# A change to a kernel

A Trainium2 kernel in raw Bass. Each change is traced through the code before it is run; then its result is given, and at the end why.

## The inputs

From the reference program:

~~~python
kernel_name = 'mk_macaron_d1_jaxref_r8_eb19ef'
_drawn_inputs = setup_inputs
def setup_inputs(seed: int=0):
    np.random.seed(seed)
    _w = jnp.asarray
    def _L0_attn_setup():
        import jax, jax.numpy as jnp
        import numpy as np
        B, T, C, H = (4, 256, 128, 16)
        D = C // H
        SCALE = float(np.sqrt(C / H))
        key = jax.random.key(seed)
        ks = jax.random.split(key, 6)
        s = 0.02
        return {'X': jax.random.normal(ks[0], (B, T, C), dtype=jnp.float32), 'Wq': jax.random.normal(ks[1], (C, C), dtype=jnp.float32) * s, 'Wk': jax.random.normal(ks[2], (C, C), dtype=jnp.float32) * s, 'Wv': jax.random.normal(ks[3], (C, C), dtype=jnp.float32) * s, 'Wo': jax.random.normal(ks[4], (C, C), dtype=jnp.float32) * s, 'bo': jax.random.normal(ks[5], (C,), dtype=jnp.float32) * s}
    _L0_attn_in = _L0_attn_setup()
    def _L0_ffn_setup():
        import jax, jax.numpy as jnp
        import numpy as np
        BLOCK = 16
        _GRID = jnp.array([0.0, 0.5, 1.0, 1.5, 2.0, 3.0, 4.0, 6.0], dtype=jnp.float32)
        _MID = jnp.array([0.25, 0.75, 1.25, 1.75, 2.5, 3.5, 5.0], dtype=jnp.float32)
        def fp4_quant_dequant(x):
            shape = x.shape
            xb = x.reshape(shape[:-1] + (shape[-1] // BLOCK, BLOCK))
            scale = jnp.max(jnp.abs(xb), axis=-1, keepdims=True) / 6.0
            scale = jnp.maximum(scale, jnp.float32(1e-12))
            xn = xb / scale
            idx = jnp.searchsorted(_MID, jnp.abs(xn))
            q = _GRID[idx] * jnp.sign(xn) * scale
            return q.reshape(shape)
        def fp4_linear(x, w):
            xq = fp4_quant_dequant(x)
            wq = fp4_quant_dequant(w)
            return jnp.einsum('bsk,nk->bsn', xq, wq)
        key = jax.random.key(seed)
        k1, k2, k3, k4 = jax.random.split(key, 4)
        H, I = (128, 352)
        x = jax.random.normal(k1, (4, 512, H), dtype=jnp.float32)
        w_gate = jax.random.normal(k2, (I, H), dtype=jnp.float32) * 0.02
        w_up = jax.random.normal(k3, (I, H), dtype=jnp.float32) * 0.02
        w_down = jax.random.normal(k4, (H, I), dtype=jnp.float32) * 0.02
        return {'x': x, 'w_gate': w_gate, 'w_up': w_up, 'w_down': w_down}
    _L0_ffn_in = _L0_ffn_setup()
    _d = {'L0_attn_X': _L0_attn_in['X'], 'L0_attn_Wq': _L0_attn_in['Wq'], 'L0_attn_Wk': _L0_attn_in['Wk'], 'L0_attn_Wv': _L0_attn_in['Wv'], 'L0_attn_Wo': _L0_attn_in['Wo'], 'L0_attn_bo': _L0_attn_in['bo'], 'L0_ffn_w_gate': _L0_ffn_in['w_gate'], 'L0_ffn_w_up': _L0_ffn_in['w_up'], 'L0_ffn_w_down': _L0_ffn_in['w_down']}
    _x0 = _d['L0_attn_X']
    _d['L0_attn_X'] = jax.random.normal(jax.random.fold_in(jax.random.key(seed), 1), (16, 256, 128), dtype=_x0.dtype)
    del _x0
    return _d
def setup_inputs(seed=0):
    import zlib
    import numpy as np
    out = dict(_drawn_inputs(seed))
    spreads = {}
    factors = {'L0_attn_Wq': 8.0,
     'L0_attn_Wk': 8.0,
     'L0_attn_Wv': 7.223,
     'L0_attn_Wo': 7.073,
     'L0_ffn_w_gate': 5.66,
     'L0_ffn_w_up': 5.501,
     'L0_ffn_w_down': 5.522}
    for name, (base, spread) in spreads.items():
        noise = np.random.default_rng([zlib.crc32(name.encode()), seed]).standard_normal(out[name].shape)
        drawn = base * np.exp(spread * noise) if base else spread * noise
        out[name] = jnp.asarray(drawn.astype(out[name].dtype))
    for name, factor in factors.items():
        out[name] = (out[name] * factor).astype(out[name].dtype)
    return out
~~~

## The kernel

This version passes the check below. Parts that the changes do not touch are left out, as marked.

~~~python
from contextlib import ExitStack
import numpy as np
import concourse.bass as bass
from concourse import mybir
F32 = mybir.dt.float32
BF16 = mybir.dt.bfloat16
I16 = mybir.dt.int16
ALU = mybir.AluOpType
ACT = mybir.ActivationFunctionType
AX_X = mybir.AxisListType.X
P = 128
T = 256
NT = T // P
H = 16
D = 8
BLOCK = 16
HG = 4
GROUPS = H // HG
# ... lines 19 to 25 stand in the diff
ROWS = SROWS + MASK_ROWS
VW = 32
SLOT = VW // 2
PAIRS = GROUPS // 2
EPS = 1e-5
SCALE_MIN = 1e-12
BELOW_ONE = float(np.float32(1.0) - np.float32(2.0) ** -24)
EXP_BITS = 0x4080
MAGIC_MUL, MAGIC_ADD = 48.0, 80.0
QSTEPS = 8
QEXPS = 6
NORMED = 4
FFN_LAG = {step: lag for lag, steps in enumerate((
    "lnS",
    "lnV lnN",
    "xq xr",
    "xT gu0 h0 gu1 h1",
    "hq hr",
    "",
    "hT0 hT1 dn0 dn1",
)) for step in steps.split()}
FFN_ORDER = "hT0 xT hT1 lnV xq gu0 lnS hq gu1 dn0 xr h0 hr h1 lnN dn1".split()
FFN2_ORDER = "hT0 xT hT1 xq gu0 lnN hq hs gu1 dn0 xr h0 xa hr h1 dn1".split()
FFN2_LAG = {"xa": 0, "hs": FFN_LAG["hr"]}
FFN2_LAG.update({step: max(0, lag - 1) for step, lag in FFN_LAG.items() if step not in ("lnS", "lnV")})
AMAX_AHEAD = 5
WHOLE_BEFORE = 2
FFN_UNROLL = 2
ALONE = FFN_LAG["hq"] - FFN_LAG["xq"]
LAST_ORDER = "hT0 dn0 hT1 dn1".split()
HALF_STEPS = 9
ATT_LAG = {step: lag for lag, steps in enumerate((
    "lnS lnA lnE",
    "lnN bias xT xTc qk c1 split c2",
    "third stack v",
    "",
    "S0 S1 S2 S3 S4 S5 S6 S7 S8 S9 S10 S11",
    "nmS nm ST0 ST1 ST2 ST3 ST4",
    "ST5 ST6 ST7 ST8 ST9 ST10 ST11 AV0 AV1 AV2 AV3 oc0 oc1",
    "oT0 oT1 n0 n1 yT yTc wo wa sS sA sE",
)) for step in steps.split()}
ATT_ORDER = """
nmS ST5 S0 oT0 third  ST6 n0 S1  ST7 nm lnN S2 stack  ST8 S3 oT1 n1 AV0 AV1 bias
ST9 oc0 xT S4  ST10 xTc lnS S5 yT  yTc ST11 lnA S6  ST0 lnE S7 wo qk c1
ST1 wa S8  ST2 split S9 AV2 AV3  ST3 c2 oc1 sS S10 v  ST4 sA S11 sE
""".split()
ATT_UNROLL = 4
PART_TURNS = 2
# ... lines 74 to 79 stand in the diff
NM_BUSY = {0: 8, 1: 5}
FFN_TURN = " ".join(f"f.{step}" for step in FFN_ORDER)
WARM = """
f.hT0 f.xT lnN f.hT1 f.xq f.gu0 xT xTc f.lnV f.gu1 qk c1 third f.hq f.h0 f.h1 lnS lnA split lnE f.xr f.lnS f.dn0 f.hr f.lnN f.dn1 v c2 stack
"""
FIRST_SCORES = """
third f.hT0 f.xT lnN f.hT1 f.xq f.gu0 xT xTc f.gu1 qk c1 f.dn0 f.dn1 f.hq f.h0 f.h1 split f.hr f.xr v c2 stack
"""
FIRST_REST = "f.hT0 f.hT1 f.dn0 f.dn1 f.hq f.hr"
REST_TRANSPOSES = "f.hT0 f.hT1 f.dn0 f.dn1"
REST_SCORES = "S0 S1 S2 lnS S3 f.hT0 S4 lnA S5 f.hT1 S6 lnE S7 f.dn0 S8 f.dn1 S9 S10 S11"
FULL = " ".join(ATT_ORDER)
FFN_TO_ATT = [(13, None, FFN_TURN), (14, 0, WARM), (15, 1, WARM), (16, 2, WARM), (17, 3, WARM), (18, 4, FIRST_SCORES),
              (19, None, FIRST_REST), (20, None, REST_TRANSPOSES), (21, 4, REST_SCORES), (None, 1, "bias"), (None, 2, "bias"),
              (None, 3, "bias"), (None, 4, "bias"), (None, 5, FULL), (None, 6, FULL), (None, 7, FULL)]
LAST_PROBS = "nmS ST5 oT0 n0  ST6 nm f.xq  ST7 oT1  ST8  ST9 n1  ST10  ST11 AV0 yT f.xr"
LAST_RESIDUAL = "f.lnN f.xa  ST0  ST1 AV1 oc0 yTc  ST2 AV2  ST3  ST4 AV3 wo f.xq oc1 wa sS sA sE"
LAST_VALUES = """
ST5  ST6 f.xT  ST7 oT0 n0  ST8  ST9 AV0  ST10  ST11 f.xr f.gu0 AV1 f.gu1 oT1 n1 oc0 yT yTc AV2 AV3 f.h0 wo f.h1 wa oc1
"""
SECOND_GATES = "f.xT f.xq f.gu0 oT0 f.gu1 f.hq n0 f.xr f.h0 f.h1 f.hr f.lnN f.xa"
THIRD_GATES = "f.hs f.xT f.xq f.gu0 oT1 f.gu1 f.hq n1"
THIRD_PRODUCTS = "f.xr f.h0 f.h1 f.hr f.lnN f.xa yT"
FOURTH_GATES = "f.hs f.hT0 f.xT f.hT1 f.xq f.gu0 yTc f.gu1 wo f.dn0 f.hq wa"
FOURTH_PRODUCTS = "f.xr f.h0 sS f.h1 sA sE f.lnN f.xa f.hr f.dn1"
ATT_TO_FFN = [(0, 16, FULL.replace("ST4", "f.lnN f.xa ST4")), (1, 17, FULL.replace("ST4", "f.lnN f.xa ST4")), (None, 18, FULL), (None, 19, FULL),
              (1, 20, LAST_PROBS), (2, 20, LAST_RESIDUAL), (2, 21, LAST_VALUES), (3, 22, SECOND_GATES),
              (4, 22, THIRD_GATES), (None, 21, "sS sA sE"), (4, 22, THIRD_PRODUCTS), (5, 22, FOURTH_GATES), (5, 22, FOURTH_PRODUCTS)]
VECTOR_COPIES = {"oc0": (14, 15), "oc1": (14,), "yTc": (13, 14), "f.xT": (0,)}
WOVEN_THIRDS = 3
# ... lines 110 to 113 left out
ATT_BANK = {"oT0": "at0", "oT1": "at0", "yT": "at0", "wo": "at0", "nm": "at1", "xT": "at1", "qk": "at1", "v": "at1"}
# ... lines 115 to 117 left out
SERIES = {k: (k, 0, 1) for k in ("xT", "qk", "v", "nm", "yT", "wo")}
# ... lines 119 to 138 left out
def first(b, n):
    return isinstance(b, int) and b < n
# ... lines 141 to 156 left out
def wait_apart(eng, semaphore, n, passed):
    eng.wait_ge(semaphore, n)
    if not isinstance(n, int):
        eng.sem_inc(passed, 1)
# ... lines 161 to 181 left out
def all_phases(eng, ffn1, att, ffn2, last, done=0):
# ... lines 183 to 196 left out
            pipeline, it, step = (ffn, ffn_it, name[2:]) if name.startswith("f.") else (att, att_it, name)
            if it is not None and 0 <= it - pipeline.lag[step] < pipeline.batches:
                assert (pipeline is ffn, it, step) not in woven
                woven.add((pipeline is ffn, it, step))
                pipeline.step(step, it, it)
    for pipeline, n in ((ffn, 0), (att, 1)):
        for it in {turn[n] for turn in turns} - {None}:
            for step, lag in pipeline.lag.items():
                assert (pipeline is ffn, it, step) in woven or not 0 <= it - lag < pipeline.batches, (it, step)
def macaron_kernel(nc, X, Wq, Wk, Wv, Wo, bo, Wg, Wu, Wd, out):
    NB, _, C = X.shape
    I = Wg.shape[0]
    KT = -(-I // P)
    KLAST = I - (KT - 1) * P
    SCALE = 1.0 / float(np.sqrt(C / H))
    LNSTEPS = 2 * NT + 1
    N_STORED = 3
    N_LOADED = 3
    assert C == P == H * D and X.shape[1] == T
    x_dram = X.rearrange("b (j p) c -> p b j c", p=P)
    out_dram = out.rearrange("b (j p) c -> p b j c", p=P)
    ctx = ExitStack()
    with ctx:
        def sb(name, shape, dt=F32, home=ctx):
            return home.enter_context(nc.sbuf_tensor(name, shape, dt))
        def sem(name):
            return ctx.enter_context(nc.semaphore(name))
        x_all = sb("x_all", [P, NB, NT, C])
        ident = sb("ident", [P, P])
# ... lines 226 to 232 stand in the diff
        wqkvo = sb("wqkvo", [P, 4, C])
        wqk = sb("wqk", [P, 2, D, H])
        wguT = sb("wguT", [P, 2, I])
        wdT = sb("wdT", [P, KT, C])
        class QuantBuffers:
            def __init__(self, n, m, turns, home=ctx):
                self.m, self.blocks = m, m // BLOCK
                self.amax, self.inv = (sb(f"{n}_{k}", [P, m // BLOCK], F32, home) for k in ("amax", "inv"))
                self.scale = sb(f"{n}_scale", [P, turns, m // BLOCK], F32, home)
                self.normed = sb(f"{n}_normed", [P, m], F32, home)
                self.odd, self.exps, self.magic, self.sum = (
                    sb(f"{n}_{k}", [P, m], BF16, home) for k in ("odd", "exps", "magic", "sum"))
                self.grid = sb(f"{n}_grid", [P, turns, m], BF16, home)
                self.out = sb(f"{n}_out", [P, turns, m], F32, home)
                self.step = sem(f"{n}_step")
                self.magic_ready = sem(f"{n}_magic_ready")
                self.ready = sem(f"{n}_ready")
        class NormBuffers:
            def __init__(self, n, turns, kept=1):
                self.kept = kept
                self.stats, self.mv = sb(f"{n}_stats", [P, NT, 6]), sb(f"{n}_mv", [P, NT, 2])
                self.var_eps, self.rstd = sb(f"{n}_var_eps", [P, NT]), sb(f"{n}_rstd", [P, kept, NT])
                self.mean_neg = sb(f"{n}_mean_neg", [P, NT])
                if turns:
                    self.out = sb(f"{n}_out", [P, turns, NT * C])
                self.shift = sb(f"{n}_shift", [P, kept, NT])
                self.step = sem(f"{n}_step")
                self.rstd_ready = sem(f"{n}_rstd_ready")
                self.mean_neg_ready = sem(f"{n}_mean_neg_ready")
                self.shift_ready = sem(f"{n}_shift_ready")
                self.out_ready = sem(f"{n}_out_ready")
        wn = 3 * KT * P
        weights_only = ExitStack()
        w_raw = sb("w_raw", [P, wn], home=weights_only)
        wn_gu = 2 * KT * P
        wquant = QuantBuffers("w", wn_gu, 1, weights_only)
        dquant = QuantBuffers("wd", wn - wn_gu, 1, weights_only)
        weights_only.close()
        probs = sb("probs", [P, CHUNKS, 512])
        oT = sb("oT", [P, OT_TURNS, PAIRS, T])
        fln = NormBuffers("fln", 2)
        f_sum, f_squares, f_unused = sb("f_sum", [P, NT]), sb("f_squares", [P, NT]), sb("f_unused", [P, 2 * NT, C], BF16)
        xquant = QuantBuffers("xq", NT * C, 2)
        hquant = QuantBuffers("hq", NT * I, 2)
        f_xT = sb("f_xT", [P, 2, T])
        f_silu = sb("f_silu", [P, NT, I])
        f_h = sb("f_h", [P, NT, I])
        f_hT = sb("f_hT", [P, KT, T])
        aln = NormBuffers("aln", 1)
        gln = NormBuffers("gln", 0, NB)
        a_xT = sb("a_xT", [P, XT_TURNS, T])
        qk_rest = sb("qk_rest", [P, 2 * T])
        qk_parts = sb("qk_parts", [P, PART_TURNS, PARTS, 2 * T], BF16)
# ... lines 286 to 298 stand in the diff
        q_dram = nc.dram_tensor("q_parts", (ATT_UNROLL, PARTS, D, H, T), BF16, kind="Internal").ap()
        k_dram = nc.dram_tensor("k_parts", (ATT_UNROLL, 2 * PARTS - 1, D, H, T), BF16, kind="Internal").ap()
        banks = [ctx.enter_context(nc.psum_tensor(f"bank{i}", [P, 512], F32)) for i in range(8)]
        s0, s1, s2, st0, st1, ot0, at0, at1 = banks
        att_ps = {"s0": s0, "s1": s1, "s2": s2, "st0": st0, "st1": st1, "ot0": ot0, "at0": at0, "at1": at1}
        def ffn_pipeline(base, steps):
            if base:
                return Pipeline(FFN2_ORDER, FFN2_LAG, FFN_UNROLL, NB, steps)
            return Pipeline(FFN_ORDER, FFN_LAG, FFN_UNROLL, NB, steps, FFN1_END)
        class FfnBanks:
            def __init__(self, gate, up, xT, hT, dn):
                self.gate, self.up, self.xT, self.hT, self.dn = gate, up, xT, hT, dn
        ffn1_ps = FfnBanks(gate=(s0, s2), up=(s1, st0), xT=st1, hT=at0, dn=ot0)
        ffn2_ps = FfnBanks(gate=(s0, at1), up=(s1, s2), xT=at1, hT=st0, dn=st1)
        X_CHUNKS = [(0, 2), (2, 6), (6, NB)]
        x_loaded = [sem(f"x_loaded{i}") for i in range(len(X_CHUNKS))]
        w_cleared, w_loaded, wd_loaded, wa_loaded, bias_loaded = (
            sem("w_cleared"), sem("w_loaded"), sem("wd_loaded"), sem("wa_loaded"), sem("bias_loaded"))
        v_cleared = sem("v_cleared")
        wqk_ready, consts, ones_ready, ones_stacked = sem("wqk_ready"), sem("consts"), sem("ones_ready"), sem("ones_stacked")
        mask_q_ready, mask_k_ready, masks_stacked = sem("mask_q_ready"), sem("mask_k_ready"), sem("masks_stacked")
        wT_filled, wT_read = sem("wT_filled"), sem("wT_read")
        h_half_ready, x_amax_ready = sem("h_half_ready"), sem("x_amax_ready")
        f_sum_ready, f_squares_ready, f_var_ready = sem("f_sum_ready"), sem("f_squares_ready"), sem("f_var_ready")
        f_xT_filled, f_xT_read = sem("f_xT_filled"), sem("f_xT_read")
        gu_filled = [sem(f"gu{j}_filled") for j in range(NT)]
        silu_ready = [sem(f"gu{j}_silu_ready") for j in range(NT)]
        h_ready = [sem(f"gu{j}_h_ready") for j in range(NT)]
        hT_filled = [sem(f"hT{j}_filled") for j in range(NT)]
        hT_read = [sem(f"hT{j}_read") for j in range(NT)]
        dn_filled, x_ready = sem("dn_filled"), sem("x_ready")
        series = sorted({name for name, _, _ in SERIES.values()})
        filled = {k: sem(f"{k}_filled") for k in series}
# ... lines 332 to 334 left out
        parts_stored, stacks_loaded, bias_added = sem("parts_stored"), sem("stacks_loaded"), sem("bias_added")
        nm_step, nm_loaded, masked, inv_ready = sem("nm_step"), sem("nm_loaded"), sem("masked"), sem("inv_ready")
        stored = sem("stored")
        last_step, last_ready, last_filled, last_x = sem("last_step"), sem("last_ready"), sem("last_filled"), sem("last_x")
        LAST = NB - 1
        last_dn = (st1, ot0)
        def halved(base, b):
            return base and isinstance(b, int) and b == LAST
        def alone(b):
            return isinstance(b, int) and b + ALONE >= NB
        passed_act = sem("passed_act")
        passed_sp, passed_pool, passed_dve, passed_pe = sem("passed_sp"), sem("passed_pool"), sem("passed_dve"), sem("passed_pe")
        CONSTS = 8
        block = ctx.enter_context(nc.Block())
        @block.sync
        def _(sp):
            def load_x(n):
                lo, hi = X_CHUNKS[n]
                sp.dma_start(x_all[:, lo:hi], x_dram[:, lo:hi]).then_inc(x_loaded[n], 16)
            load_x(0)
            raw = w_raw[:, :].rearrange("p (t c) -> p t c", c=P)
            for n, w in ((0, Wg), (KT, Wu)):
                sp.dma_start(raw[:, n:n + KT - 1, :], w[0:(KT - 1) * P, :].rearrange("(t p) c -> p t c", p=P)).then_inc(w_loaded, 16)
                sp.dma_start(raw[0:KLAST, n + KT - 1, :], w[(KT - 1) * P:I, :]).then_inc(w_loaded, 16)
            load_x(1)
            sp.dma_start(w_raw[:, wn_gu:wn_gu + I], Wd).then_inc(wd_loaded, 16)
            load_x(2)
            for n, w in enumerate((Wq, Wk, Wv, Wo)):
                sp.dma_start(wqkvo[:, n, :], w).then_inc(wa_loaded, 16)
            for j in range(NT):
                sp.dma_start(bias2[:, j, :], bo.rearrange("(o c) -> o c", o=1).to_broadcast([P, C])).then_inc(bias_loaded, 16)
            words = v_stack_words.shape[2]
            sp.wait_ge(consts, 7)
            sp.dma_start(v_stack_words, zeros_bf[:, 0:HG, :].rearrange("p h k -> p (h k)").unsqueeze(1)
# ... lines 369 to 375 stand in the diff
                             rows[:, :].unsqueeze(1).to_broadcast([MASK_ROWS, ATT_UNROLL * H, T])).then_inc(masks_stacked, 16)
            def stack(b, s, it):
                wait_apart(sp, parts3_ready, b + 1, passed_sp)
                if not first(b, 1):
                    wait_apart(sp, stacks_loaded, 16 * N_LOADED * b, passed_sp)
                for parts, first_part, n, lo in ((q_dram, 0, PARTS, 0), (k_dram, 0, PARTS, T), (k_dram, PARTS, PARTS - 1, T)):
                    sp.dma_start(parts[s, first_part:first_part + n].rearrange("i d h t -> (d h) i t"),
                                 qk_parts[:, s % PART_TURNS, 0:n, lo:lo + T]).then_inc(parts_stored, 16)
                wait_apart(sp, parts_stored, 16 * N_STORED * (b + 1), passed_sp)
                if not first(b, ATT_UNROLL):
                    wait_apart(sp, filled["ST"], CHUNKS * (b - ATT_UNROLL + 1), passed_sp)
                part = D * H * T
                for stack, parts, apart in ((q_stack, q_dram[s], 0), (k_stack, k_dram[s], part)):
                    turns = bass.AP(parts.tensor, parts.offset, [[H * T, PARTS * D], [apart, PARTS], [1, H * T]])
# ... lines 390 to 402 stand in the diff
            att.peeled(range(att.end, att.stop))
            with sp.Fori(0, LAST, 1) as b:
                wait_apart(sp, x_ready, b + NB + 1, passed_sp)
                sp.dma_start(out_dram[:, b, :, :], x_all[:, b, :, :]).then_inc(stored, 16)
            for j in range(NT):
                sp.wait_ge(last_x, j + 1)
                sp.dma_start(out_dram[:, LAST, j, :], x_all[:, LAST, j, :]).then_inc(stored, 16)
            sp.wait_ge(stored, 16 * (LAST + NT))
        @block.gpsimd
        def _(pool):
            nc.gpsimd.memset(ones[:, :], 1.0).then_inc(ones_ready, 1)
            nc.gpsimd.memset(half_power[:, :], -0.5).then_inc(consts, 1)
            nc.gpsimd.memset(minus_one[:, :], -1.0).then_inc(consts, 1)
            nc.gpsimd.memset(ident[:, :], 0.0).then_inc(consts, 1)
            nc.gpsimd.memset(ident_bf[:, :], 0.0).then_inc(consts, 1)
            nc.gpsimd.memset(zeros_bf[:, :, :], 0.0).then_inc(consts, 1)
            pool.wait_ge(consts, 5)
            nc.gpsimd.affine_select(out=ident[:, :], in_=ident[:, :], compare_op=ALU.not_equal, fill=1.0,
                                    base=0, pattern=[[-1, P]], channel_multiplier=1).then_inc(consts, 1)
            nc.gpsimd.affine_select(out=ident_bf[:, :], in_=ident_bf[:, :], compare_op=ALU.not_equal, fill=1.0,
                                    base=0, pattern=[[-1, P]], channel_multiplier=1).then_inc(consts, 1)
            def inverse_std(ln, n):
                pool.wait_ge(ln.step, LNSTEPS * (n + 1))
                nc.gpsimd.tensor_tensor(ln.mean_neg[:, :], ln.mv[:, :, 0], minus_one[:, :], ALU.mult).then_inc(ln.mean_neg_ready, 1)
                at = n
                if ln.kept == 1:
                    at = 0
                    if not first(n, 1):
                        pool.wait_ge(ln.out_ready, NT * n)
# ... lines 432 to 435 left out
            def rescale(q, n, s):
                pool.wait_ge(q.step, QSTEPS * (n + 1))
                nc.gpsimd.tensor_tensor(
                    q.out[:, s, :].rearrange("p (n k) -> p n k", k=BLOCK), q.grid[:, s, :].rearrange("p (n k) -> p n k", k=BLOCK),
                    q.scale[:, s, :].unsqueeze(2).to_broadcast([P, q.blocks, BLOCK]), ALU.mult).then_inc(q.ready, 1)
            def rescale_half(j, s, ready):
                n = hquant.blocks // NT
                nc.gpsimd.tensor_tensor(
                    hquant.out[:, s, I * j:I * j + I].rearrange("p (n k) -> p n k", k=BLOCK),
                    hquant.grid[:, s, I * j:I * j + I].rearrange("p (n k) -> p n k", k=BLOCK),
                    hquant.scale[:, s, n * j:n * j + n].unsqueeze(2).to_broadcast([P, n, BLOCK]), ALU.mult).then_inc(ready, 1)
# ... lines 447 to 492 left out
            def third_parts(b, s, it):
# ... lines 494 to 496 left out
                nc.gpsimd.tensor_tensor(qk_parts[:, s % PART_TURNS, 2, :], qk_rest[:, :], qk_parts[:, s % PART_TURNS, 1, :],
                                        ALU.subtract).then_inc(parts3_ready, 1)
# ... lines 499 to 526 left out
            nc.gpsimd.memset(v_slots(0, ATT_UNROLL)[:, :, :, D:D + 1], 1.0).then_inc(consts, 1)
# ... lines 528 to 536 left out
            all_phases(pool, ffn1, Pipeline(ATT_ORDER, ATT_LAG, ATT_UNROLL, NB, pool_steps), ffn2, {}, 4)
        @block.scalar
        def _(act):
# ... lines 540 to 550 left out
            def ffn(base, ps):
# ... lines 552 to 578 left out
                def down(b, s, it):
                    act.wait_ge(dn_filled, b + base + 1)
                    nc.scalar.copy(x_all[:, b, :, :].rearrange("p j c -> p (j c)"), ps.dn[:, 0:NT * C]).then_inc(x_ready, 1)
                def x_copy(b, s, it):
# ... lines 583 to 587 left out
                    nc.scalar.copy(f_xT[:, s, :], ps.xT[:, 0:T]).then_inc(f_xT_read, 1)
# ... lines 589 to 595 left out
                def h_copy(j):
                    def f(b, s, it):
# ... lines 598 to 601 left out
                        nc.scalar.copy(f_hT[:, 0:KT - 1, cols],
                                       ps.hT[:, 0:(KT - 1) * P].rearrange("p (t c) -> p t c", c=P)).then_inc(hT_read[j], 1)
                        nc.scalar.copy(f_hT[0:KLAST, KT - 1, cols], ps.hT[0:KLAST, (KT - 1) * P:KT * P]).then_inc(hT_read[j], 1)
# ... lines 605 to 610 left out
                    steps.update({f"gu{j}": gate_silu(j), f"hT{j}": h_copy(j)})
                return ffn_pipeline(base, steps)
            def wait_filled(step, b):
                k, n = count(step, b)
                act.wait_ge(filled[k], n)
                return att_ps[ATT_BANK[step]], taken[k]
            def a_norm(b, s, it):
                norm_apply(aln, aln, 0, b, b, (filled["xT"], b) if not first(b, 1) else None)
            def a_x_copy(b, s, it):
                ps, done = wait_filled("xT", b)
                if not first(b, XT_TURNS):
                    act.wait_ge(filled["v"], b - XT_TURNS + 1)
                nc.scalar.copy(a_xT[:, s % XT_TURNS, :], ps[:, 0:T]).then_inc(done, 1)
            def first_parts(b, s, it):
                ps, _ = wait_filled("qk", b)
                if not first(b, PART_TURNS):
                    act.wait_ge(parts_stored, 16 * N_STORED * (b - PART_TURNS + 1))
                nc.scalar.copy(qk_parts[:, s % PART_TURNS, 0, :], ps[:, :]).then_inc(parts1_ready, 1)
            def second_parts(b, s, it):
                act.wait_ge(taken["qk"], b + 1)
                nc.scalar.copy(qk_parts[:, s % PART_TURNS, 1, :], qk_rest[:, :]).then_inc(parts2_ready, 1)
            def v_copy(b, s, it):
                ps, done = wait_filled("v", b)
                if first(b, 1):
                    act.wait_ge(consts, CONSTS)
                if not first(b, ATT_UNROLL):
                    act.wait_ge(filled["AV"], GROUPS * (b - ATT_UNROLL + 1))
                nc.scalar.copy(v_slots(s, 1)[:, :, :, 0:D],
                               ps[:, 0:T].rearrange("p (j h d) -> p j h d", j=NT, d=D)).then_inc(done, 1)
            def nm_copy(b, s, it):
# ... lines 641 to 647 stand in the diff
                    ps, done = wait_filled(f"ST{c}", b)
                    if in_tail(c, b):
                        ps = att_ps[TAIL_BANKS[TAIL.index((b, c))]]
                    if not first(b, 1):
                        act.wait_ge(filled["AV"], GROUPS * (b - 1) + g + 1)
                    nc.scalar.activation(probs[:, c, :], ps[:, :], ACT.Exp, scale=SCALE).then_inc(done, 1)
                return f
            def o_copy(pair):
                def f(b, s, it):
                    if copied_by_vector(f"oc{pair}", b):
                        return
                    act.wait_ge(filled["AV"], GROUPS * b + 2 * pair + 2)
                    if not first(b, OT_TURNS):
                        act.wait_ge(filled["oT"], NT * (b - OT_TURNS + 1))
                    nc.scalar.copy(oT[:, s % OT_TURNS, pair, :], att_ps[AV_BANK][:, 0:T]).then_inc(taken["AV"], 1)
                return f
            def y_copy(b, s, it):
                if copied_by_vector("yTc", b):
                    return
                ps, done = wait_filled("yT", b)
                if not first(b, 1):
                    act.wait_ge(filled["wo"], b)
                nc.scalar.copy(yT[:, :], ps[:, 0:T]).then_inc(done, 1)
            ffn1, ffn2 = ffn(0, ffn1_ps), ffn(NB, ffn2_ps)
            act.wait_ge(consts, 1)
            nc.scalar.activation(f_silu[:, 0, 0:NT], half_power[:, :], ACT.Silu)
            ffn1.peeled([0, 1, 2])
            act.wait_ge(wT_filled, 1)
            for n in range(2):
                nc.scalar.copy(wguT[:, n, :], banks[n][:, 0:I]).then_inc(wT_read, 1)
# ... lines 678 to 681 left out
            steps = {"lnN": a_norm, "xTc": a_x_copy, "c1": first_parts, "c2": second_parts, "v": v_copy, "nm": nm_copy, "yTc": y_copy}
            steps.update({f"ST{c}": exp(c) for c in range(CHUNKS)})
            steps.update({f"oc{pair}": o_copy(pair) for pair in range(PAIRS)})
            def last_copy(j):
                def f():
                    act.wait_ge(last_filled, j + 1)
                    nc.scalar.copy(x_all[:, LAST, j, :], last_dn[j][:, 0:C]).then_inc(last_x, 1)
# ... lines 689 to 691 left out
            all_phases(act, ffn1, Pipeline(ATT_ORDER, ATT_LAG, ATT_UNROLL, NB, steps), ffn2, last, 5)
        @block.vector
        def _(dve):
# ... lines 695 to 697 left out
            def quantise(*jobs, x_with_amax=None):
# ... lines 699 to 702 left out
                for q, s, n, src, released, ready in jobs:
                    if q is not x_with_amax:
                        for source in ready:
                            dve.wait_ge(*source)
                        nc.vector.tensor_reduce(q.amax[:, :], blocks(q, src), AX_X, ALU.max, apply_absolute_value=True).then_inc(q.step, 1)
# ... lines 708 to 719 left out
                for q, s, n, src, released, ready in jobs:
                    wait(q, n, 3)
                    nc.vector.scalar_tensor_tensor(out=blocks(q, q.normed[:, :]), in0=blocks(q, src), scalar=BELOW_ONE,
                                                   in1=q.inv[:, :].unsqueeze(2).to_broadcast([P, q.blocks, BLOCK]),
                                                   op0=ALU.mult, op1=ALU.mult).then_inc(q.step, 1)
                for q, s, n, src, released, ready in jobs:
                    wait(q, n, 4)
                    upper = q.normed[:, :].bitcast(I16).rearrange("p (n two) -> p n two", two=2)[:, :, 1]
                    nc.vector.tensor_scalar(q.odd[:, :].bitcast(I16), upper, 1, None, ALU.bitwise_or).then_inc(q.step, 1)
# ... lines 729 to 732 left out
            def round_fp4(*jobs, magic_here=()):
# ... lines 734 to 740 left out
                for q, s, n in jobs:
                    dve.wait_ge(q.step, QSTEPS * n + QEXPS + 1)
                    nc.vector.tensor_tensor(q.grid[:, s, :], q.sum[:, :], q.magic[:, :], ALU.subtract).then_inc(q.step, 1)
# ... lines 744 to 763 left out
            def round_weights(q, x_job):
                round_fp4(x_job, (q, 0, 0), magic_here=(xquant,))
                dve.wait_ge(q.step, QSTEPS)
                nc.vector.tensor_tensor(q.out[:, 0, :].rearrange("p (n k) -> p n k", k=BLOCK),
                                        q.grid[:, 0, :].rearrange("p (n k) -> p n k", k=BLOCK),
                                        q.scale[:, 0, :].unsqueeze(2).to_broadcast([P, q.blocks, BLOCK]), ALU.mult).then_inc(q.ready, 1)
            def quantise_half(j, s):
# ... lines 771 to 775 left out
                nc.vector.tensor_reduce(q.amax[:, blk], blocks(f_h[:, j, :]), AX_X, ALU.max, apply_absolute_value=True).then_inc(last_step, 1)
# ... lines 777 to 783 left out
                nc.vector.scalar_tensor_tensor(out=blocks(q.normed[:, cols]), in0=blocks(f_h[:, j, :]), scalar=BELOW_ONE,
                                               in1=q.inv[:, blk].unsqueeze(2).to_broadcast([P, n, BLOCK]),
                                               op0=ALU.mult, op1=ALU.mult).then_inc(last_step, 1)
                dve.wait_ge(last_step, done + 4)
                upper = q.normed[:, cols].bitcast(I16).rearrange("p (n two) -> p n two", two=2)[:, :, 1]
                nc.vector.tensor_scalar(q.odd[:, cols].bitcast(I16), upper, 1, None, ALU.bitwise_or).then_inc(last_step, 1)
# ... lines 790 to 797 left out
                nc.vector.tensor_tensor(q.grid[:, s, cols], q.sum[:, cols], q.magic[:, cols], ALU.subtract).then_inc(last_step, 1)
            def ffn(base, ps):
# ... lines 800 to 844 left out
                    return f
                def x_copy(b, s, it):
                    if base and copied_by_vector("f.xT", b):
                        dve.wait_ge(f_xT_filled, b + base + 1)
                        dve.wait_ge(gu_filled[NT - 1], b + base - 1)
                        nc.vector.tensor_copy(f_xT[:, s, :], ps.xT[:, 0:T]).then_inc(f_xT_read, 1)
                def x_amax(b, s, it):
                    if first(b, AMAX_AHEAD):
                        return
                    dve.wait_ge(fln.out_ready, NT * (b + base + 1))
                    nc.vector.tensor_reduce(xquant.amax[:, :], fln.out[:, s, :].rearrange("p (n k) -> p n k", k=BLOCK), AX_X, ALU.max,
                                            apply_absolute_value=True).then_inc(x_amax_ready, 1)
                steps = {"xq": quantise_x, "xr": round_x, "hq": quantise_both, "hr": round_both, "xT": x_copy}
                steps.update({f"h{j}": gate_up(j) for j in range(NT)})
                if base:
                    steps["xa"] = x_amax
                return ffn_pipeline(base, steps)
            def wait_filled(step, b):
                k, n = count(step, b)
                dve.wait_ge(filled[k], n)
                return att_ps[ATT_BANK[step]], taken[k]
            def a_stats(b, s, it):
                dve.wait_ge(x_ready, b + 1)
                norm_stats(aln, b, b)
            def rest(b, s, it):
                dve.wait_ge(parts1_ready, b + 1)
                if not first(b, 1):
                    dve.wait_ge(parts3_ready, b)
                nc.vector.tensor_tensor(qk_rest[:, :], att_ps[ATT_BANK["qk"]][:, :], qk_parts[:, s % PART_TURNS, 0, :],
                                        ALU.subtract).then_inc(taken["qk"], 1)
# ... lines 875 to 897 stand in the diff
                    v = ps[:, 0:H * SLOT].rearrange("p (h w) -> p h w", w=SLOT)
                    if not first(b, 1):
                        dve.wait_ge(filled["yT"], b)
                    nc.vector.reciprocal(row_inv[:, j, :], v[:, :, D]).then_inc(inv_ready, 1)
                    dve.wait_ge(inv_ready, NT * b + j + 1)
                    nc.vector.tensor_tensor(y[:, j, :].rearrange("p (h d) -> p h d", d=D), v[:, :, 0:D],
                                            row_inv[:, j, :].unsqueeze(2).to_broadcast([P, H, D]), ALU.mult).then_inc(done, 1)
                return f
            def wo_add(b, s, it):
                ps, done = wait_filled("wo", b)
                dve.wait_ge(bias_added, b + 1)
                xb = x_all[:, b, :, :].rearrange("p j c -> p (j c)")
                nc.vector.tensor_tensor(xb, ps[:, 0:NT * C], xb, ALU.add).then_inc(done, 1)
            def o_copy(pair):
                def f(b, s, it):
                    if copied_by_vector(f"oc{pair}", b):
                        dve.wait_ge(filled["AV"], GROUPS * b + 2 * pair + 2)
                        dve.wait_ge(filled["oT"], NT * (b - OT_TURNS + 1))
                        nc.vector.tensor_copy(oT[:, s % OT_TURNS, pair, :], att_ps[AV_BANK][:, 0:T]).then_inc(taken["AV"], 1)
                return f
            def y_copy(b, s, it):
                if copied_by_vector("yTc", b):
                    ps, done = wait_filled("yT", b)
                    dve.wait_ge(filled["wo"], b)
                    nc.vector.tensor_copy(yT[:, :], ps[:, 0:T]).then_inc(done, 1)
            def out_stats(b, s, it):
                wait_apart(dve, taken["wo"], b + 1, passed_dve)
                norm_stats(gln, b, b)
            ffn1, ffn2 = ffn(0, ffn1_ps), ffn(NB, ffn2_ps)
# ... lines 927 to 932 left out
            all_phases(dve, ffn1, Pipeline(ATT_ORDER, ATT_LAG, ATT_UNROLL, NB, steps), ffn2, {})
        @block.tensor
        def _(pe):
            def keep_busy(bank, times):
                for _ in range(times):
                    nc.tensor.matmul(bank[:, :], zeros_bf[:, 0, :], zeros_bf[:, :, :].rearrange("p h k -> p (h k)"), start=True, stop=True)
# ... lines 939 to 956 left out
            def ffn(base, ps):
                def x_transpose(b, s, it):
                    n = b + base
                    if base:
                        if first(b, 1):
                            pe.wait_ge(taken["nm"], NB)
# ... lines 963 to 1036 left out
            def bank_for(step, b, it):
# ... lines 1038 to 1048 left out
                return att_ps[ATT_BANK[step]], filled[SERIES[step][0]]
# ... lines 1050 to 1055 left out
            def qk(b, s, it):
                ps, done = bank_for("qk", b, it)
                if first(b, 1):
                    pe.wait_ge(wqk_ready, 4)
                pe.wait_ge(taken["xT"], b + 1)
                for n in range(2):
                    last = nc.tensor.matmul(ps[:, T * n:T * n + T], wqk[:, n].rearrange("c d h -> c (d h)"), a_xT[:, s % XT_TURNS, :], start=True, stop=True)
                last.then_inc(done, 1)
            def v(b, s, it):
                ps, done = bank_for("v", b, it)
                pe.wait_ge(taken["xT"], b + 1)
                for j in range(NT):
                    last = nc.tensor.matmul(ps[:, C * j:C * j + C], a_xT[:, s % XT_TURNS, P * j:P * j + P], wqkvo[:, 2, :], start=True, stop=True)
                last.then_inc(done, 1)
            def scores(c):
                j, h0, n = (0, 4 * c, 4) if c < 4 else (1, 2 * (c - 4), 2)
                keys = P * (j + 1)
                def f(b, s, it):
                    ps, done = bank_for(f"S{c}", b, it)
                    if c == 0 and first(b, 1):
                        pe.wait_ge(ones_stacked, 16)
                        pe.wait_ge(masks_stacked, 16 * 2)
                    if c == 0:
                        pe.wait_ge(stacks_loaded, 16 * N_LOADED * (b + 1))
                    for h in range(n):
                        last = nc.tensor.matmul(ps[:, keys * h:keys * h + keys], q_stack[0:ROWS, s, h0 + h, P * j:P * j + P],
                                                k_stack[0:ROWS, s, h0 + h, 0:keys], start=True, stop=True)
                    last.then_inc(done, 1)
                return f
            def nm_transpose(b, s, it):
# ... lines 1086 to 1095 stand in the diff
                def f(b, s, it):
                    if in_tail(c, b):
                        bank = TAIL_BANKS[TAIL.index((b, c))]
                        name, n = scores_taken_before(bank, b, c)
                        pe.wait_ge(taken[name], n)
                        ps, done = att_ps[bank], filled["ST"]
                    else:
                        ps, done = bank_for(f"ST{c}", b, it)
                    if c == 0:
                        pe.wait_ge(nm_loaded, 16 * (b + 1))
                    heads, k0, q0 = (range(2 * r, 2 * r + 2), 0, 0) if r < 2 else (range(HG), P, P)
                    w = T - q0
                    for n, h in enumerate(heads):
                        last = nc.tensor.matmul(ps[:, w * n:w * n + w], k_stack[0:SROWS, s, HG * g + h, k0:k0 + P],
                                                q_stack[0:SROWS, s, HG * g + h, q0:T], start=True, stop=True)
                    last.then_inc(done, 1)
                return f
            def attend(g):
                pair, half = g // 2, g % 2
                def window(s, j, i):
                    head = 2 * HG * pair + 2 * i + half
                    at = VW * head + (0 if half else SLOT)
                    return v_stack[:, s, j, at:at + VW]
                def f(b, s, it):
                    ps = att_ps[AV_BANK]
                    if half == 0:
                        if g == 0 and first(b, 1):
                            pe.wait_ge(x_ready, NB)
                        else:
                            pe.wait_ge(taken["AV"], PAIRS * b + pair)
# ... lines 1126 to 1137 left out
                    last.then_inc(filled["AV"], 1)
# ... lines 1139 to 1159 left out
            steps = {"xT": a_x_transpose, "qk": qk, "v": v, "nm": nm_transpose, "yT": y_transpose, "wo": wo}
# ... lines 1161 to 1167 left out
            all_phases(pe, ffn1, Pipeline(ATT_ORDER, ATT_LAG, ATT_UNROLL, NB, steps), ffn2, last, 5)
# ... lines 1169 to 1186 left out
~~~

## The check

Each version is built for the chip and then run in the instruction-level simulator with its race detector on. The run must end, and the outputs must be finite and agree with the reference within bounds. A version can fail by a data race, a semaphore race, a deadlock, NaN or inf, wrong values, a read of memory that it has not written, or a refusal by the build. The simulator fills memory that was never written with NaN and refuses most reads of bytes that still belong to an earlier tile.

## Change 1, to the kernel above

~~~diff
--- before.py
+++ after.py
@@ -19,7 +19,8 @@
 CHUNKS = 3 * GROUPS
 PARTS = 3
 QROWS = PARTS * PARTS * D
-SROWS = QROWS + PARTS
+NM_PARTS = 2
+SROWS = QROWS + NM_PARTS
 MASK_RUN = 5
 MASK_ROWS = -(-T // MASK_RUN)
 MASK_POWER = 25
@@ -74,6 +75,7 @@
 OT_TURNS = 2
 XT_TURNS = 2
 NM_TURNS = ATT_UNROLL - 1
+NM_BUFFERS = 2
 FFN1_END = 13
 WEIGHTS_BUSY = 13
 X_BUSY = ({2: 10, 11: 6, 12: 6, 13: 3, 14: 3, 15: 3}, {1: 14, 2: 8, 3: 6})
@@ -226,7 +228,7 @@
         ident_bf = sb("ident_bf", [P, P], BF16)
         zeros_bf = sb("zeros_bf", [P, HG, P], BF16)
         mask_q, mask_k = sb("mask_q", [MASK_ROWS, T], BF16), sb("mask_k", [MASK_ROWS, T], BF16)
-        ones = sb("ones", [PARTS, T], BF16)
+        ones = sb("ones", [NM_PARTS, T], BF16)
         half_power = sb("half_power", [P, NT])
         minus_one = sb("minus_one", [P, NT])
         bias2 = sb("bias2", [P, NT, C])
@@ -286,13 +288,13 @@
         q_stack = sb("q_stack", [P, ATT_UNROLL, H, T], BF16)
         k_stack = sb("k_stack", [P, ATT_UNROLL, H, T], BF16)
         v_stack = sb("v_stack", [P, ATT_UNROLL, NT, H * VW])
-        nm = sb("nm", [P, NT, H])
-        nm_rest = sb("nm_rest", [P, NT, H])
-        nm_parts = sb("nm_parts", [P, NT, PARTS, H], BF16)
-        nmT = sb("nmT", [PARTS * H, ATT_UNROLL, T], BF16)
+        nm = sb("nm", [P, NM_BUFFERS, NT, H])
+        nmT = sb("nmT", [NM_PARTS * H, ATT_UNROLL, T], BF16)
         row_inv = sb("row_inv", [P, NT, H])
         y = sb("y", [P, NT, C])
         yT = sb("yT", [P, T])
+        def nm_halves(s):
+            return nm[:, s % NM_BUFFERS].bitcast(BF16).rearrange("p j (h two) -> p j h two", two=2)
         def v_slots(s, n):
             return v_stack[:, s:s + n].rearrange("p s j (h w) -> p (s j) h w", w=VW)[:, :, :, SLOT:VW]
         v_stack_words = v_stack[:, :, :, :].rearrange("p s j w -> p (s j w)").bitcast(BF16).rearrange("p (n w) -> p n w", w=HG * P)
@@ -369,7 +371,7 @@
                          .to_broadcast([P, v_stack_words.shape[1], words])).then_inc(v_cleared, 16)
             sp.wait_ge(ones_ready, 1)
             sp.dma_start(k_stack[QROWS:SROWS, :, :, :].rearrange("p s h t -> p (s h) t"),
-                         ones[:, :].unsqueeze(1).to_broadcast([PARTS, ATT_UNROLL * H, T])).then_inc(ones_stacked, 16)
+                         ones[:, :].unsqueeze(1).to_broadcast([NM_PARTS, ATT_UNROLL * H, T])).then_inc(ones_stacked, 16)
             for stack, rows, ready, steps in ((q_stack, mask_q, mask_q_ready, MASK_RUN + 1), (k_stack, mask_k, mask_k_ready, MASK_RUN + 2)):
                 sp.wait_ge(ready, steps)
                 sp.dma_start(stack[SROWS:ROWS, :, :, :].rearrange("p s h t -> p (s h) t"),
@@ -390,13 +392,13 @@
                     sp.dma_start(stack[0:QROWS, s], turns).then_inc(stacks_loaded, 16)
                 width = HG * P
                 sp.dma_start(q_stack[QROWS:SROWS, s].rearrange("p h t -> p (h t)").rearrange("p (n w) -> p n w", w=width),
-                             zeros_bf[0:PARTS].rearrange("p h k -> p (h k)").unsqueeze(1)
-                             .to_broadcast([PARTS, H * T // width, width])).then_inc(stacks_loaded, 16)
+                             zeros_bf[0:NM_PARTS].rearrange("p h k -> p (h k)").unsqueeze(1)
+                             .to_broadcast([NM_PARTS, H * T // width, width])).then_inc(stacks_loaded, 16)
             def load_nm(b, s, it):
                 wait_apart(sp, taken["nm"], b + 1, passed_sp)
                 if not first(b, NM_TURNS):
                     wait_apart(sp, filled["ST"], CHUNKS * (b - NM_TURNS + 1), passed_sp)
-                sp.dma_start(q_stack[QROWS:SROWS, s, :, :], nmT[:, s, :]).then_inc(nm_loaded, 16)
+                sp.dma_start(q_stack[QROWS:SROWS, s, :, :], nmT[:, s, :].rearrange("(h i) t -> i h t", i=NM_PARTS)).then_inc(nm_loaded, 16)
             att = Pipeline(ATT_ORDER, ATT_LAG, ATT_UNROLL, NB, {"stack": stack, "nm": load_nm})
             att.peeled(range(att.start))
             att.loop(sp)
@@ -641,7 +643,7 @@
                 ps, done = wait_filled("nm", b)
                 if not first(b, NM_TURNS):
                     act.wait_ge(nm_loaded, 16 * (b - NM_TURNS + 1))
-                nc.scalar.copy(nmT[:, s, :], ps[0:PARTS * H, 0:P].bitcast(BF16)).then_inc(done, 1)
+                nc.scalar.copy(nmT[:, s, :], ps[0:NM_PARTS * H, 0:P].bitcast(BF16)).then_inc(done, 1)
             def exp(c):
                 g = c // 3
                 def f(b, s, it):
@@ -875,23 +877,16 @@
             def row_max(c):
                 def f(b, s, it):
                     ps, done = wait_filled(f"S{c}", b)
-                    if c == 0 and not first(b, 1):
-                        dve.wait_ge(nm_step, 4 * (b - 1) + 2)
+                    if c == 0 and not first(b, NM_BUFFERS):
+                        dve.wait_ge(filled["nm"], b - NM_BUFFERS + 1)
                     j, h0, n = (0, 4 * c, 4) if c < 4 else (1, 2 * (c - 4), 2)
-                    nc.vector.tensor_reduce(nm[:, j, h0:h0 + n], ps[:, :].rearrange("p (h k) -> p h k", h=n), AX_X,
+                    nc.vector.tensor_reduce(nm[:, s % NM_BUFFERS, j, h0:h0 + n], ps[:, :].rearrange("p (h k) -> p h k", h=n), AX_X,
                                             ALU.max, negate=True).then_inc(done, 1)
                 return f
             def split_max(b, s, it):
                 dve.wait_ge(taken["S"], CHUNKS * (b + 1))
-                if not first(b, 1):
-                    dve.wait_ge(filled["nm"], b)
-                nc.vector.tensor_copy(nm_parts[:, :, 0, :], nm[:, :, :]).then_inc(nm_step, 1)
-                dve.wait_ge(nm_step, 4 * b + 1)
-                nc.vector.tensor_tensor(nm_rest[:, :, :], nm[:, :, :], nm_parts[:, :, 0, :], ALU.subtract).then_inc(nm_step, 1)
-                dve.wait_ge(nm_step, 4 * b + 2)
-                nc.vector.tensor_copy(nm_parts[:, :, 1, :], nm_rest[:, :, :]).then_inc(nm_step, 1)
-                dve.wait_ge(nm_step, 4 * b + 3)
-                nc.vector.tensor_tensor(nm_parts[:, :, 2, :], nm_rest[:, :, :], nm_parts[:, :, 1, :], ALU.subtract).then_inc(nm_step, 1)
+                halves = nm_halves(s)
+                nc.vector.tensor_tensor(halves[:, :, :, 0], nm[:, s % NM_BUFFERS, :, :], halves[:, :, :, 1], ALU.subtract).then_inc(nm_step, 1)
             def normalise(j):
                 def f(b, s, it):
                     ps, done = wait_filled(f"oT{j}", b)
@@ -1086,10 +1081,10 @@
                 ps, done = bank_for("nm", b, it)
                 if isinstance(b, int):
                     keep_busy(ps, NM_BUSY.get(b, 0))
-                wait_apart(pe, nm_step, 4 * (b + 1), passed_pe)
-                o = ps[0:PARTS * H, 0:P].bitcast(BF16)
+                wait_apart(pe, nm_step, b + 1, passed_pe)
+                o = ps[0:NM_PARTS * H, 0:P].bitcast(BF16)
                 for j in range(NT):
-                    last = nc.tensor.transpose(o[:, P * j:P * j + P], nm_parts[:, j, :, :].rearrange("p i h -> p (i h)"), ident_bf[:, :])
+                    last = nc.tensor.transpose(o[:, P * j:P * j + P], nm_halves(s)[:, j].rearrange("p h i -> p (h i)"), ident_bf[:, :])
                 last.then_inc(done, 1)
             def scores_T(c):
                 g, r = c // 3, c % 3
~~~

### Trace

1. The diff, in order.
 - Constants: `NM_PARTS = 2`, `SROWS = QROWS + NM_PARTS`, `NM_BUFFERS = 2`.
 - `ones` shrinks from 3 rows to 2.
 - `nm` gains a buffer dimension. `nm_rest` and `nm_parts` go. `nmT` shrinks from 48 to 32 partitions. `nm_halves(s)` is a BF16 view of `nm`.
 - SP: the ones DMA and the zeros DMA cover 2 rows. `load_nm` reads `nmT` through `rearrange("(h i) t -> i h t", i=NM_PARTS)`.
 - ACT: `nm_copy` copies 32 PSUM partitions of `at1`.
 - DVE: `row_max` writes `nm[:, s % 2]` and waits on `filled["nm"]`. `split_max` becomes one in-place subtract with one `nm_step` increment.
 - PE: `nm_transpose` waits `nm_step >= b + 1` and transposes the interleaved view.

2. Row layout. QROWS is 3·3·8 = 72, so SROWS is 74. MASK_ROWS is ceil(256/5) = 52, so ROWS is 126, down from 127. The ones fill k_stack rows 72–73, and `stack[SROWS:ROWS]` puts masks on 74–125. `scores` reads 0:126 and `scores_T` reads 0:74. The stack, ones and mask DMAs cover 0–71, 72–73 and 74–125 with no gap or overlap. The zeros DMA clears q rows 72–73 before each batch's scores, and `stacks_loaded` still receives three increments of 16. `zeros_bf[0:2]` and the `ones` broadcast both have two partitions. This closes.

3. Does the halves view pick the right parts? `nm[:, k]` is [128, 2, 16] F32. As BF16 it is [128, 2, 32], split to (h two). The existing code takes `[:, :, 1]` of a two-way I16 view and calls it `upper`, so index 1 is the high half. High is nm truncated to bf16, and index 0 receives bf16(nm − high). High plus low approximates nm to about 2^-16. The lost remainder shifts every exponent of one query row alike, and `normalise` divides by the row sum held in column D, so the shift cancels. No wrong values arise here.

4. Is the in-place subtract legal? `nc.vector.tensor_tensor(halves[..., 0], nm[...], halves[..., 1], ALU.subtract)` reads a 4-byte word and its upper half, then writes the lower half of that same word. The output element lies inside its own input element and in no other element's. The Trainium skill, in "VectorE: DVE Perf Modes", gives `tensor_tensor` no two-port mode, and its 2x_1P mode needs 16-bit unit-step tensors, which fp32 in0 and step-2 operands rule out. The element order is therefore plain. Both inputs start at partition 0, so the quadrant hang does not apply. The low half is defined afterwards and the high half is untouched.

5. Do the removed waits leave a hazard on DVE? The four old operations were chained by `nm_step`. The single operation still has `dve.wait_ge(taken["S"], CHUNKS * (b + 1))`, which covers the twelve `row_max` writes: 12 for b=0, 24 for b=1. `nm_rest` and `nm_parts` have no remaining reader in the hunks.

6. Buffer reuse. `row_max(b)` with c=0 waits `filled["nm"] >= b − 1` for b ≥ 2. At b=2 the value is 1, meaning transpose 0 has finished reading buffer 0. At b=3 the value is 2, for buffer 1. At b=15 the value is 14, meaning transpose 13 is done, also buffer 1. SERIES maps `nm` to its own semaphore, one increment per batch. Transpose b−2 itself waited on split b−2, so the write after that split is ordered too. Chunks 1 to 11 follow c=0 on the queue. The slot parity s % 2 agrees with b % 2, since the unroll is 4.

7. Can that wait deadlock? S has lag 4 and nm has lag 5, so nm(b−2) is one turn earlier than nm(b−1), which shares a turn with S(b). Transpose b−2 needs split b−2, issued before S(b) on DVE. There is no cycle.

8. `nm_step` counts one per batch. PE waits 1 for b=0, 2 for b=1 and 16 for b=15. All increments come from one DVE queue in order, so each value has one meaning.

9. Transpose shapes. The input `nm_halves(s)[:, j]` merges to a contiguous [128, 32]. The output is `o[:, 128j:128j+128]`, with o being [32, 256] in BF16. Pairs fill aligned words, as the PSUM page requires of a 2-byte transpose. Result row 2h+i holds part i of head h. `nm_copy` reads [32, 256] BF16 from PSUM into `nmT[:, s, :]` of equal shape. ACT waits on `filled["nm"]` first.

10. `load_nm`: which source bytes does the new pattern name? Previously the source was `nmT[:, s, :]`, 48 partitions in dim 0 in the order (i h), matching the destination. Now partition 2h+i must feed destination row 72+i, slot h. The source becomes i with a step of one partition and count 2, then h with a step of two partitions and count 16, then t. Dim 1 therefore steps whole partitions of an SBUF tensor. The Trainium skill, "DMA: Bandwidth & Descriptors", says an SBUF-side pattern of this kind builds and runs but mis-addresses, because the partition comes from dim 0 only and later steps stay within that partition's row. Its exemption concerns a destination walked through a shape register, which these lines do not use.

11. That rule in numbers. An `nmT` row is 4·256·2 = 2048 bytes. The h step is 4096 bytes. For s=0, h=0 reads bytes 0–511 of partitions 0 and 1, which is right. h=1 reads from byte 4096, beyond the tensor's 2048. h=15 reads from 61440. After `nmT` come `row_inv` (128 bytes), `y` (1024) and `yT` (1024), about 2176 bytes in all, with no further `sb` call in the printed lines that follow. At the first batch `yT` is unwritten, and most heads point past every declared tensor. No wait can close this, since it is an address. A simulator that indexes the tensor flatly would instead find partition 2h+i; the printed lines do not settle which model applies.

12. `load_nm` ordering: `taken["nm"]` covers the copy and `filled["ST"]` covers the reuse of rows 72–73. Only the address is in doubt.

13. Weighing. Layout, arithmetic, semaphores and buffering all close. The one exposed line is the `"(h i) t -> i h t"` source of `load_nm`, which by the DMA rule reads outside `nmT` from the first batch, on every schedule. The forecast is a read of unwritten or outside bytes, held with moderate confidence because flat indexing would give exactly the intended data.

Verdict before the run: it reads memory that it has not written, or goes out of bounds (chance of passing: 46 in 100).

### Result

The version was refused by the build.

~~~text
AssertionError: Cannot rearrange SBTensorHandle or PSumTensorHandle across different partitions
  line 179, in peeled: self.iteration(it, it)
  line 176, in iteration: self.step(name, it, turn)
  line 173, in step: self.steps[name](b, (turn - self.lag[name]) % self.unroll, it)
  line 401, in load_nm: sp.dma_start(q_stack[QROWS:SROWS, s, :, :], nmT[:, s, :].rearrange("(h i) t -> i h t", i=NM_PARTS)).then_inc(nm_loaded, 16)
~~~

## Trying a fix

Step 10 found the fault: the `"(h i) t -> i h t"` source in `load_nm` steps partitions in dim 1. Line 401's assertion, "across different partitions", refuses it during the build. The repair needs each part's heads on consecutive partitions, so parts move to the free dimension.

~~~diff
--- before.py
+++ after.py
@@ -290,5 +290,5 @@
         v_stack = sb("v_stack", [P, ATT_UNROLL, NT, H * VW])
         nm = sb("nm", [P, NM_BUFFERS, NT, H])
-        nmT = sb("nmT", [NM_PARTS * H, ATT_UNROLL, T], BF16)
+        nmT = sb("nmT", [H, ATT_UNROLL, NM_PARTS * T], BF16)
         row_inv = sb("row_inv", [P, NT, H])
         y = sb("y", [P, NT, C])
@@ -399,5 +399,6 @@
                 if not first(b, NM_TURNS):
                     wait_apart(sp, filled["ST"], CHUNKS * (b - NM_TURNS + 1), passed_sp)
-                sp.dma_start(q_stack[QROWS:SROWS, s, :, :], nmT[:, s, :].rearrange("(h i) t -> i h t", i=NM_PARTS)).then_inc(nm_loaded, 16)
+                for i in range(NM_PARTS):
+                    sp.dma_start(q_stack[QROWS + i:QROWS + i + 1, s, :, :], nmT[:, s, T * i:T * i + T]).then_inc(nm_loaded, 16)
             att = Pipeline(ATT_ORDER, ATT_LAG, ATT_UNROLL, NB, {"stack": stack, "nm": load_nm})
             att.peeled(range(att.start))
@@ -643,6 +644,6 @@
                 ps, done = wait_filled("nm", b)
                 if not first(b, NM_TURNS):
-                    act.wait_ge(nm_loaded, 16 * (b - NM_TURNS + 1))
-                nc.scalar.copy(nmT[:, s, :], ps[0:NM_PARTS * H, 0:P].bitcast(BF16)).then_inc(done, 1)
+                    act.wait_ge(nm_loaded, 16 * NM_PARTS * (b - NM_TURNS + 1))
+                nc.scalar.copy(nmT[:, s, :], ps[0:H, 0:NM_PARTS * P].bitcast(BF16)).then_inc(done, 1)
             def exp(c):
                 g = c // 3
@@ -1083,7 +1084,8 @@
                     keep_busy(ps, NM_BUSY.get(b, 0))
                 wait_apart(pe, nm_step, b + 1, passed_pe)
-                o = ps[0:NM_PARTS * H, 0:P].bitcast(BF16)
-                for j in range(NT):
-                    last = nc.tensor.transpose(o[:, P * j:P * j + P], nm_halves(s)[:, j].rearrange("p h i -> p (h i)"), ident_bf[:, :])
+                o = ps[0:H, 0:NM_PARTS * P].bitcast(BF16)
+                for i in range(NM_PARTS):
+                    for j in range(NT):
+                        last = nc.tensor.transpose(o[:, T * i + P * j:T * i + P * j + P], nm_halves(s)[:, j, :, i], ident_bf[:, :])
                 last.then_inc(done, 1)
             def scores_T(c):
@@ -1098,5 +1100,5 @@
                         ps, done = bank_for(f"ST{c}", b, it)
                     if c == 0:
-                        pe.wait_ge(nm_loaded, 16 * (b + 1))
+                        pe.wait_ge(nm_loaded, 16 * NM_PARTS * (b + 1))
                     heads, k0, q0 = (range(2 * r, 2 * r + 2), 0, 0) if r < 2 else (range(HG), P, P)
                     w = T - q0
~~~

Each load now takes 16 consecutive partitions into one row, with no partition rearrangement. Both printed `nm_loaded` waits count 32 per batch, and the next load still follows `ST0`'s wait through the next transpose. `nmT` grows by 2048 bytes per partition, which the listed tensors seem to leave room for. The four transposes fill 256 of 512 words of `at1`. The in-place subtract and strided transpose input remain untested, so the odds are good but not certain. Chance of passing: 77 in 100.

The patched version passed the check.

The run confirms the patched version as a whole, in the check and not on a chip; no hunk was tested alone. It cures the fault and keeps the two-part split, the two `nm` buffers and the single in-place subtract, the last of which the forecast called untested. The word "needs" in the try is too strong: one load per head, from partitions 2h and 2h+1 into rows 72 and 73, would permute no partition either, but that was not run. It gives up one load and two transposes per batch for two and four, and `nmT` takes 4096 bytes per partition instead of 2048. That `at1` is free for the transposes rests on `bank_for`, most of whose lines are left out; only the pass speaks for it.

## Why change 1 failed

The deciding rule is the builder's own: `rearrange` on an `SBTensorHandle`, as the message puts it and as `nc.sbuf_tensor` gives here, may not split the partition dim and move a factor of it. Before the change `nm_parts` held each row as part, then head, and `"p i h -> p (i h)"` kept that order through the transpose. The plain view `nmT[:, s, :]` therefore already had the order that `q_stack` needs, and no partition had to be reordered.

On a chip. The build refuses this version, so no program exists and nothing reaches a chip.

The trace in hindsight. Step 10 found the right line and the right property, a later dim that steps whole partitions, but assumed that `rearrange` would hand such a view to the DMA. It took "builds and runs" as settling the builder, and never asked whether `"(h i) t -> i h t"` can be formed on an SBUF tensor at all.

Step 11's byte offsets, with h=15 at 61440, therefore describe reads that no run makes. Step 13's "on every schedule" falls with them, and the flat indexing behind the estimate of 46 was never an option. Step 9 had the origin in hand: "Result row 2h+i holds part i of head h".

The counts in steps 2, 5, 6 and 8 hold on recount. The in-place subtract that step 4 cleared stands unchanged in the patched version, which passed; no second fault showed.

To carry over. When a change alters the order in which values land on partitions, check whether a later view must split an SBUF tensor's dim 0 and move a factor of it. Here the builder refuses such a `rearrange`; make the order on the free axis before or during the transpose, or move the rows with separate DMAs.
